# A change to a kernel

A Trainium2 kernel in Tile. Each change is traced through the code before it is run; then its result is given, and at the end why.

## The reference

~~~python
import numpy as np
import jax
import jax.numpy as jnp
def _softmax(x, axis=-1):
    return jax.nn.softmax(x, axis=axis)
def _gelu(x):
    return jax.nn.gelu(x, approximate=True)
def _silu(x):
    return jax.nn.silu(x)
def _sigmoid(x):
    return jax.nn.sigmoid(x)
def _layernorm(x, axis=-1, eps=1e-05):
    m = jnp.mean(x, axis=axis, keepdims=True)
    v = jnp.var(x, axis=axis, keepdims=True)
    return (x - m) / jnp.sqrt(v + eps)
def _scatter_add(tgt, idx, src, axis=0):
    return tgt.at[idx].add(src)
def _segment_sum(src, seg, n):
    return jax.ops.segment_sum(src, seg, n)
kernel_name = 'mk_macaron_d1_jaxref_r8_032874'
def setup_inputs(seed: int=0):
    np.random.seed(seed)
    _w = jnp.asarray
    def _L0_attn_setup():
        import jax, jax.numpy as jnp
        import numpy as np
        BATCH, SEQ, D_MODEL, N_HEADS, D_HEAD = (2, 256, 256, 16, 128)
        ATTN_SCALE = np.sqrt(D_HEAD).astype(np.float32)
        IGNORE = jnp.float32(-100000.0)
        key = jax.random.key(seed)
        ks = jax.random.split(key, 5)
        init = 1.0 / np.sqrt(D_MODEL)
        return {'x': jax.random.normal(ks[0], (BATCH, SEQ, D_MODEL), jnp.float32), 'W_Q': jax.random.normal(ks[1], (N_HEADS, D_MODEL, D_HEAD), jnp.float32) * init, 'W_K': jax.random.normal(ks[2], (N_HEADS, D_MODEL, D_HEAD), jnp.float32) * init, 'W_V': jax.random.normal(ks[3], (N_HEADS, D_MODEL, D_HEAD), jnp.float32) * init, 'W_O': jax.random.normal(ks[4], (N_HEADS, D_HEAD, D_MODEL), jnp.float32) * init, 'b_Q': jnp.zeros((N_HEADS, D_HEAD), jnp.float32), 'b_K': jnp.zeros((N_HEADS, D_HEAD), jnp.float32), 'b_V': jnp.zeros((N_HEADS, D_HEAD), jnp.float32), 'b_O': jnp.zeros((D_MODEL,), jnp.float32)}
    _L0_attn_in = _L0_attn_setup()
    def _L0_ffn_setup():
        import jax, jax.numpy as jnp
        import numpy as np
        H = 256
        E = 8
        TOP_K = 2
        I_MOE = 176
        I_SH = 704
        BS, NT = (2, 64)
        key = jax.random.key(seed)
        ks = jax.random.split(key, 7)
        s = lambda d: (1.0 / np.sqrt(d)).astype(np.float32)
        return {'hidden_states': jax.random.normal(ks[0], (BS, NT, H), jnp.float32), 'gate_w': jax.random.normal(ks[1], (E, H), jnp.float32) * s(H), 'w1': jax.random.normal(ks[2], (E, 2 * I_MOE, H), jnp.float32) * s(H), 'w2': jax.random.normal(ks[3], (E, H, I_MOE), jnp.float32) * s(I_MOE), 'shared_gate_up_w': jax.random.normal(ks[4], (2 * I_SH, H), jnp.float32) * s(H), 'shared_down_w': jax.random.normal(ks[5], (H, I_SH), jnp.float32) * s(I_SH), 'shared_gate_w': jax.random.normal(ks[6], (1, H), jnp.float32) * s(H)}
    _L0_ffn_in = _L0_ffn_setup()
    _d = {'L0_attn_x': _L0_attn_in['x'], 'L0_attn_W_Q': _L0_attn_in['W_Q'], 'L0_attn_W_K': _L0_attn_in['W_K'], 'L0_attn_W_V': _L0_attn_in['W_V'], 'L0_attn_W_O': _L0_attn_in['W_O'], 'L0_attn_b_Q': _L0_attn_in['b_Q'], 'L0_attn_b_K': _L0_attn_in['b_K'], 'L0_attn_b_V': _L0_attn_in['b_V'], 'L0_attn_b_O': _L0_attn_in['b_O'], 'L0_ffn_gate_w': _L0_ffn_in['gate_w'], 'L0_ffn_w1': _L0_ffn_in['w1'], 'L0_ffn_w2': _L0_ffn_in['w2'], 'L0_ffn_shared_gate_up_w': _L0_ffn_in['shared_gate_up_w'], 'L0_ffn_shared_down_w': _L0_ffn_in['shared_down_w'], 'L0_ffn_shared_gate_w': _L0_ffn_in['shared_gate_w']}
    _x0 = _d['L0_attn_x']
    _d['L0_attn_x'] = jax.random.normal(jax.random.fold_in(jax.random.key(seed), 1), (4, 256, 256), dtype=_x0.dtype)
    del _x0
    return _d
def reference(L0_attn_x, L0_attn_W_Q, L0_attn_W_K, L0_attn_W_V, L0_attn_W_O, L0_attn_b_Q, L0_attn_b_K, L0_attn_b_V, L0_attn_b_O, L0_ffn_gate_w, L0_ffn_w1, L0_ffn_w2, L0_ffn_shared_gate_up_w, L0_ffn_shared_down_w, L0_ffn_shared_gate_w):
    def _L0_attn_ref(x, W_Q, W_K, W_V, W_O, b_Q, b_K, b_V, b_O):
        import jax, jax.numpy as jnp
        import numpy as np
        BATCH, SEQ, D_MODEL, N_HEADS, D_HEAD = (2, 256, 256, 16, 128)
        ATTN_SCALE = np.sqrt(D_HEAD).astype(np.float32)
        IGNORE = jnp.float32(-100000.0)
        q = jnp.einsum('bpd,hde->bphe', x, W_Q) + b_Q
        k = jnp.einsum('bpd,hde->bphe', x, W_K) + b_K
        v = jnp.einsum('bpd,hde->bphe', x, W_V) + b_V
        scores = jnp.einsum('bqhe,bkhe->bhqk', q, k) / ATTN_SCALE
        S = x.shape[1]
        causal = jnp.tril(jnp.ones((S, S), bool))
        scores = jnp.where(causal, scores, IGNORE)
        attn = jax.nn.softmax(scores, axis=-1)
        z = jnp.einsum('bkhe,bhqk->bqhe', v, attn)
        out = jnp.einsum('bqhe,hed->bqd', z, W_O) + b_O
        return out
    def _L0_ffn_ref(hidden_states, gate_w, w1, w2, shared_gate_up_w, shared_down_w, shared_gate_w):
        import jax, jax.numpy as jnp
        import numpy as np
        H = 256
        E = 8
        TOP_K = 2
        I_MOE = 176
        I_SH = 704
        BS, NT = (2, 64)
        bs, nt, h = hidden_states.shape
        x = hidden_states.reshape(-1, h)
        T = x.shape[0]
        gu = x @ shared_gate_up_w.T
        g, u = jnp.split(gu, 2, axis=-1)
        shared = jax.nn.silu(g) * u @ shared_down_w.T
        shared = jax.nn.sigmoid(x @ shared_gate_w.T) * shared
        logits = x @ gate_w.T
        probs = jax.nn.softmax(logits.astype(jnp.float32), axis=-1)
        top_w, top_i = jax.lax.top_k(probs, TOP_K)
        top_w = top_w / jnp.sum(top_w, axis=-1, keepdims=True)
        combine = jnp.zeros((T, E), top_w.dtype).at[jnp.arange(T)[:, None], top_i].set(top_w)
        gu_e = jnp.einsum('th,eih->tei', x, w1)
        ge, ue = jnp.split(gu_e, 2, axis=-1)
        he = jax.nn.silu(ge) * ue
        ye = jnp.einsum('tei,ehi->teh', he, w2)
        out = jnp.einsum('teh,te->th', ye, combine.astype(x.dtype)) + shared
        return out.reshape(bs, nt, h)
    x = L0_attn_x
    x = x + 0.5 * _L0_ffn_ref(_layernorm(x, axis=-1), L0_ffn_gate_w, L0_ffn_w1, L0_ffn_w2, L0_ffn_shared_gate_up_w, L0_ffn_shared_down_w, L0_ffn_shared_gate_w)
    x = x + _L0_attn_ref(_layernorm(x, axis=-1), L0_attn_W_Q, L0_attn_W_K, L0_attn_W_V, L0_attn_W_O, L0_attn_b_Q, L0_attn_b_K, L0_attn_b_V, L0_attn_b_O)
    x = x + 0.5 * _L0_ffn_ref(_layernorm(x, axis=-1), L0_ffn_gate_w, L0_ffn_w1, L0_ffn_w2, L0_ffn_shared_gate_up_w, L0_ffn_shared_down_w, L0_ffn_shared_gate_w)
    return x
_drawn_inputs = setup_inputs
def setup_inputs(seed=0):
    import zlib
    import numpy as np
    out = dict(_drawn_inputs(seed))
    spreads = {'L0_attn_b_Q': (0.0, 0.1),
     'L0_attn_b_K': (0.0, 0.1),
     'L0_attn_b_V': (0.0, 0.1),
     'L0_attn_b_O': (0.0, 0.1)}
    factors = {}
    for name, (base, spread) in spreads.items():
        noise = np.random.default_rng([zlib.crc32(name.encode()), seed]).standard_normal(out[name].shape)
        drawn = base * np.exp(spread * noise) if base else spread * noise
        out[name] = jnp.asarray(drawn.astype(out[name].dtype))
    for name, factor in factors.items():
        out[name] = (out[name] * factor).astype(out[name].dtype)
    return out
~~~

## The kernel

This version passes the check below.

~~~python
import math
from contextlib import ExitStack
import concourse.bass as bass
import concourse.tile as tile
from concourse import mybir
from concourse.masks import make_identity
from concourse._compat import with_exitstack
F32 = mybir.dt.float32
F32R = mybir.dt.float32r
BF16 = mybir.dt.bfloat16
I32 = mybir.dt.int32
AF = mybir.ActivationFunctionType
ALU = mybir.AluOpType
AX = mybir.AxisListType
P = 128
B, S, D = 4, 256, 256
H, DH = 16, 128
E, IM, ISH = 8, 176, 704
NT = B * S // P
TPB = 4
NB = NT // TPB
TB = TPB * P
DC = D // P
GU = 2 * IM
REST = IM - P
HALF = 64
NSC = ISH // P
GH = 2
NG = H // GH
SLOT_TILES = 2 * NT + E - 1
NEG = -1.0e30
LN_EPS = 1e-5
SCALE = 1.0 / math.sqrt(DH)
CONSTS = {
    "ident": P, "before": P, "iota": P, "mask": 3 * P, "rank": NT * E, "thr": E * NT,
    "edge": SLOT_TILES + 1, "tok": 2 * NT,
}
@with_exitstack
def tile_macaron(
    ctx: ExitStack,
    tc: tile.TileContext,
    x,
    w_route,
    w_gu,
    w_down,
    w_sgu,
    w_sdown,
    w_heads,
    b_qkv,
    b_o,
    consts,
    out,
):
    nc = tc.nc
    const = ctx.enter_context(tc.tile_pool(name="const", bufs=1))
    work = ctx.enter_context(tc.tile_pool(name="work", bufs=2))
    small = ctx.enter_context(tc.tile_pool(name="small", bufs=1))
    psum = ctx.enter_context(tc.tile_pool(name="psum", bufs=2, space=bass.MemoryType.PSUM))
    dram = ctx.enter_context(tc.tile_pool(name="dram", bufs=1, space=bass.MemoryType.DRAM))
    def ps_a(name):
        return psum.tile([P, 512], F32, tag="a", name=name, bufs=4)
    def ps_b(name):
        return psum.tile([P, 512], F32, tag="b", name=name)
    def ps_c(name):
        return psum.tile([P, 512], F32, tag="c", name=name)
    normed = dram.tile([B * S, D], F32, name="normed")
    results = dram.tile([SLOT_TILES * P, D], F32, name="results")
    def keep(name, shape, dtype=F32):
        return const.tile(list(shape), dtype, tag=name, name=name)
    def carve(area, start, shape, dtype=None):
        size = math.prod(shape)
        if dtype == BF16:
            size //= 2
        v = area[:, start : start + size]
        if dtype is not None:
            v = v.bitcast(dtype)
        if len(shape) == 2:
            v = v.rearrange("p (a b) -> p a b", b=shape[1])
        elif len(shape) == 3:
            v = v.rearrange("p (a b c) -> p a b c", b=shape[1], c=shape[2])
        return v
    W = DC * GH * DH
    m = {}
    def area(name, phase, size, dtype):
        return work.tile([P, size], dtype, tag=name, name=f"{name}_{phase}", bufs=1)
    def area_a(phase):
        t = area("area_a", phase, E * DC * GU, F32R)
        if phase != 2:
            m["w1lo"] = t.rearrange("p (e i) -> p e i", e=E)
            m["w1lo_flat"] = t
            return
        m["wqk0"] = [[carve(t, (q * 2 + i) * W, [DC, GH * DH]) for i in range(2)] for q in range(2)]
        m["wo"] = [carve(t, (4 + i) * W, [GH, D]) for i in range(2)]
        m["wv"] = [carve(t, (6 + i) * W, [DC, GH * DH]) for i in range(2)]
        m["z"] = [[carve(t, 8 * W + i * TB, [TB]) for i in range(2)]]
    def area_b(phase):
        t1 = area("area_b1", phase, 6 * TB, F32R)
        t2 = area("area_b2", phase, 5 * TB, F32 if phase == 2 else F32R)
        if phase != 2:
            m["hid"] = [carve((t1, t2)[i // 6], i % 6 * TB, [TB]) for i in range(11)]
            return
        m["wqk1"] = [[carve(t1, (q * 2 + i) * W, [DC, GH * DH]) for i in range(2)] for q in range(2)]
        m["z"].append([carve(t1, 4 * W + i * TB, [TB]) for i in range(2)])
        m["v"] = [carve(t2, 2 * b * TB, [TPB, GH * DH]) for b in range(2)]
        m["aT"] = [carve(t2, 4 * TB, [3 * P])]
    def area_c(phase):
        t1 = area("area_c1", phase, 2688, F32 if phase == 2 else F32R)
        t2 = area("area_c2", phase, 1536, F32)
        if phase == 2:
            m["q"] = [carve(t1, b * TB, [TB]) for b in range(2)]
            m["k"] = [carve(t1, (2 + b) * TB, [TB]) for b in range(2)]
            m["aT"].append(carve(t1, 4 * TB, [3 * P]))
            m["s"] = [carve(t2, b * 3 * P, [3, P]) for b in range(4)]
            return
        m["xgT"] = [[carve(t1, (b * 2 + i) * D, [DC, P]) for i in range(2)] for b in range(3)]
        m["hT"] = [carve(t1, 1536 + b * 384, [2, P]) for b in range(3)]
        m["hL"] = [carve(t1, 1536 + b * 384 + 256, [P]) for b in range(3)]
        m["xg"] = [carve(t2, b * D, [D]) for b in range(4)]
        m["y"] = [carve(t2, 1024 + b * D, [D]) for b in range(2)]
        J = SLOT_TILES
        m["past"] = carve(t2, 0, [2 * NT, J + 1])
        m["here"] = carve(t2, 2 * NT * (J + 1), [2, 2 * NT, J], BF16)
        m["at"] = carve(t2, 1024, [2, NT, E])
    xt = [keep(f"x{blk}", [P, TPB, D]) for blk in range(NB)]
    def load_x(blk, t0, t1):
        rows = slice((blk * TPB + t0) * P, (blk * TPB + t1) * P)
        nc.sync.dma_start(xt[blk][:, t0:t1, :], x[rows, :].rearrange("(t p) d -> p t d", p=P))
    cst = keep("cst", [P, sum(CONSTS.values())])
    part, at = {}, 0
    for name, size in CONSTS.items():
        part[name] = cst[:, at : at + size]
        at += size
    ident = part["ident"]
    mask = part["mask"].rearrange("p (b k) -> p b k", k=P)
    rank = part["rank"].rearrange("p (t e) -> p t e", e=E)
    thr = part["thr"].rearrange("p (e j) -> p e j", e=E)
    tok = part["tok"].rearrange("p (i t) -> p i t", i=2)
    def split(raw, hi, lo, lo_eng=None):
        nc.scalar.copy(hi, raw)
        (lo_eng or nc.vector).tensor_tensor(lo, raw, hi, ALU.subtract)
    def staged(name, shape, src, queue):
        t = work.tile(shape, F32, tag="stage", name=name, bufs=3)
        queue.dma_start(t, src)
        return t
    half = keep("half", [P, TPB])
    nc.gpsimd.memset(half, -0.5)
    wr = [keep(f"wr{i}", [P, DC, P], F32R) for i in range(2)]
    for i in range(2):
        nc.gpsimd.memset(wr[i].bitcast(F32), 0.0)
    def router_weights():
        raw = staged("wr_raw", [P, DC, E + 1], w_route, nc.sync)
        split(raw, wr[0][:, :, : E + 1], wr[1][:, :, : E + 1])
    wsgu = [keep(f"wsgu{i}", [P, 11, DC, P], F32R) for i in range(2)]
    def sgu_weights(c):
        n = slice(c, min(c + 2, 11))
        raw = staged(f"sgu{c}", [P, n.stop - n.start, DC, P], w_sgu[:, n], nc.sync)
        split(raw, wsgu[0][:, n], wsgu[1][:, n])
    wsdown = [keep(f"wsdown{i}", [P, NSC + 1, D], F32R) for i in range(2)]
    def sdown_weights(c):
        n = slice(c, c + 2)
        raw = staged(f"sdown{c}", [P, 2, D], w_sdown[:, n], nc.sync)
        split(raw, wsdown[0][:, n], wsdown[1][:, n])
    one8 = keep("one8", [P, E])
    nc.gpsimd.memset(one8, 1.0)
    ones = keep("ones", [P, P], BF16)
    nc.gpsimd.memset(ones, 1.0)
    hid = [keep(f"hid{i}", [P, 2 * P]) for i in range(2)]
    for t in hid:
        nc.gpsimd.memset(t[:, P:], 0.0)
    w1hi = keep("w1hi", [P, E, DC * GU], F32R)
    w2 = [keep(f"w2{i}", [P, E, 2, D], F32R) for i in range(2)]
    before = keep("before", [P, P], BF16)
    def gu_weights(n, e, lo_eng):
        raw = staged(f"w1_{n}_{e}", [P, DC * GU], w_gu[:, e, :], nc.sync)
        if n == 1:
            nc.scalar.copy(w1hi[:, e], raw)
        lo_eng.tensor_tensor(m["w1lo"][:, e], raw, w1hi[:, e], ALU.subtract)
    def down_weights(e, lo_eng):
        raw = staged(f"w2_{e}", [P, 2, D], w_down[e], nc.sync)
        split(raw, w2[0][:, e], w2[1][:, e], lo_eng)
    def passes(ps, ws, xs, start, stop):
        for i, (a, b) in enumerate(((0, 0), (0, 1), (1, 0))):
            nc.tensor.matmul(ps, ws[a], xs[b], start=start and i == 0, stop=stop and i == 2)
    xT = [[keep(f"xT{blk}{i}", [P, DC, TB], F32R) for i in range(2)] for blk in range(NB)]
    xn = {}
    mvs, rss = {}, {}
    def stats(blk, n, tt):
        nm = f"{n}_{blk}"
        if tt == 0:
            mvs[blk] = small.tile([P, TPB, 2], F32, tag="mv", name=f"mv_{nm}", bufs=2)
        st = small.tile([P, 6], F32, tag="st", name=f"st_{nm}_{tt}", bufs=4)
        nc.vector.bn_stats(st, xt[blk][:, tt, :])
        return lambda: nc.vector.bn_aggr(mvs[blk][:, tt, :], st)
    def root(blk, n):
        rss[blk] = rs = small.tile([P, TPB], F32, tag="rs", name=f"rs_{n}_{blk}", bufs=2)
        nc.vector.tensor_scalar(rs, mvs[blk][:, :, 1], LN_EPS, None, ALU.add)
        nc.gpsimd.tensor_tensor(rs, rs, half, ALU.pow)
    def measure(blk, n):
        for f in [stats(blk, n, tt) for tt in range(TPB)]:
            f()
        root(blk, n)
    def norm(blk, n):
        xn[n, blk] = t = work.tile([P, TPB, D], F32, tag="xn", name=f"xn_{n}_{blk}", bufs=1)
        for tt in range(TPB):
            nc.vector.tensor_scalar(
                t[:, tt, :], xt[blk][:, tt, :], mvs[blk][:, tt, 0:1], rss[blk][:, tt : tt + 1],
                ALU.subtract, ALU.mult,
            )
        if n != 2:
            nc.sync.dma_start(
                normed[blk * TB : (blk + 1) * TB, :].rearrange("(t p) d -> p t d", p=P), t
            )
    def turn(blk, n):
        pts = [ps_b(f"lnp_{n}_{blk}_{dc}") for dc in range(DC)]
        for dc in range(DC):
            for tt in range(TPB):
                nc.tensor.transpose(
                    pts[dc][:, tt * P : (tt + 1) * P], xn[n, blk][:, tt, dc * P : (dc + 1) * P], ident
                )
            nc.scalar.copy(xT[blk][0][:, dc, :], pts[dc])
            nc.vector.tensor_tensor(xT[blk][1][:, dc, :], pts[dc], xT[blk][0][:, dc, :], ALU.subtract)
    lg = {}
    lT = {}
    def stat(n, name, shape=(P, NT), dt=F32):
        return small.tile(list(shape), dt, tag=name, name=f"{name}_{n}")
    def logits(blk, n):
        pl = ps_b(f"pl_{n}_{blk}")
        for dc in range(DC):
            passes(pl, [w[:, dc, :] for w in wr], [t[:, dc, :] for t in xT[blk]], dc == 0, dc == DC - 1)
        lT[blk] = work.tile([P, TB], F32, tag="h", name=f"lT_{n}_{blk}")
        nc.vector.tensor_copy(lT[blk][: E + 1, :], pl[: E + 1, :])
    def logits_turn(blk, n):
        if blk == 0:
            lg[n] = stat(n, "lg", (P, NT, E + 1))
        pt = ps_b(f"plt_{n}_{blk}")
        for tt in range(TPB):
            nc.tensor.transpose(
                pt[:, tt * 16 : tt * 16 + E + 1], lT[blk][: E + 1, tt * P : (tt + 1) * P],
                ident[: E + 1, : E + 1],
            )
        nc.vector.tensor_copy(
            lg[n][:, blk * TPB : (blk + 1) * TPB, :],
            pt[:, : TPB * 16].rearrange("p (t e) -> p t e", e=16)[:, :, : E + 1],
        )
    def route(n):
        lo = lg[n][:, :, :E]
        oh = stat(n, "oh", (P, 2, NT, E))
        gates = stat(n, "gates", (P, 3, NT))
        def spread(t):
            return t.unsqueeze(2).to_broadcast([P, NT, E])
        def first_max(src, k, oh_k):
            m = stat(n, f"m{k}")
            nc.vector.tensor_reduce(m, src, AX.X, ALU.max)
            eq = stat(n, "eq", (P, NT, E))
            nc.vector.tensor_tensor(eq, src, spread(m), ALU.is_equal)
            nc.vector.tensor_mul(eq, eq, rank)
            r = stat(n, "r")
            nc.vector.tensor_reduce(r, eq, AX.X, ALU.max)
            nc.vector.tensor_tensor(oh_k, eq, spread(r), ALU.is_equal)
            return m
        m1 = first_max(lo, 1, oh[:, 0])
        rest = stat(n, "rest", (P, NT, E))
        nc.vector.scalar_tensor_tensor(rest, oh[:, 0], -3.0e38, lo, ALU.mult, ALU.add)
        m2 = first_max(rest, 2, oh[:, 1])
        both = stat(n, "both", (P, NT + 1, E), BF16)
        nc.vector.memset(both[:, NT, :], 0.0)
        nc.vector.tensor_tensor(both[:, :NT, :], oh[:, 0], oh[:, 1], ALU.add)
        nc.vector.tensor_sub(gates[:, 0, :], m1, m2)
        nc.vector.tensor_sub(gates[:, 1, :], m2, m1)
        nc.vector.tensor_copy(gates[:, 2, :], lg[n][:, :, E])
        nc.scalar.activation(gates, gates, AF.Tanh, scale=0.5)
        nc.vector.tensor_scalar(gates, gates, 0.25, 0.25, ALU.mult, ALU.add)
        yield gates, None, None
        pr = ps_b(f"pr_{n}")
        nc.tensor.matmul(
            pr[:, : (NT + 1) * E], before, both.rearrange("p t e -> p (t e)"), start=True, stop=False
        )
        for t in range(NT):
            nc.tensor.matmul(
                pr[:, (t + 1) * E : (NT + 1) * E].rearrange("p (t e) -> p t e", e=E),
                ones,
                both[:, t : t + 1, :].to_broadcast([P, NT - t, E]),
                start=False,
                stop=t == NT - 1,
            )
        rk = stat(n, "rk", (P, NT + 1, E))
        nc.vector.tensor_copy(rk, pr[:, : (NT + 1) * E].rearrange("p (t e) -> p t e", e=E))
        more = stat(n, "more", (P, E, NT))
        nc.vector.tensor_tensor(
            more, rk[:, NT, :].unsqueeze(2).to_broadcast([P, E, NT]), thr, ALU.is_gt
        )
        nt_e = stat(n, "nt_e", (P, E))
        nc.vector.tensor_reduce(nt_e, more, AX.X, ALU.add)
        end = stat(n, "end", (P, E))
        nc.vector.tensor_tensor_scan(end, one8, nt_e, 0.0, ALU.mult, ALU.add)
        first = stat(n, "first", (P, E))
        nc.vector.tensor_sub(first, end, nt_e)
        nc.vector.scalar_tensor_tensor(
            rk[:, :NT, :], first.unsqueeze(1).to_broadcast([P, NT, E]), float(P), rk[:, :NT, :],
            ALU.mult, ALU.add,
        )
        atk = m["at"]
        nc.vector.tensor_tensor(
            atk, oh, rk[:, :NT, :].unsqueeze(1).to_broadcast([P, 2, NT, E]), ALU.mult
        )
        slot = stat(n, "slot", (P, 2 * NT))
        nc.vector.tensor_reduce(slot, atk.rearrange("p k t e -> p (k t) e"), AX.X, ALU.add)
        J = SLOT_TILES
        past = m["past"]
        nc.vector.tensor_tensor(
            past,
            slot.unsqueeze(2).to_broadcast([P, 2 * NT, J + 1]),
            part["edge"].unsqueeze(1).to_broadcast([P, 2 * NT, J + 1]),
            ALU.is_ge,
        )
        tiles = stat(n, "tiles", (P, 2 * NT))
        nc.vector.tensor_reduce(tiles, past, AX.X, ALU.add)
        place = stat(n, "place", (P, 2 * NT))
        nc.vector.scalar_tensor_tensor(place, tiles, -float(P), slot, ALU.mult, ALU.add)
        nc.vector.tensor_scalar(place, place, float(P), None, ALU.add)
        yield gates, None, None
        nc.vector.tensor_tensor(past[:, :, :J], past[:, :, :J], past[:, :, 1:], ALU.subtract)
        here = m["here"]
        for i in range(2):
            for k in range(2):
                ts = slice(k * NT, (k + 1) * NT)
                nc.vector.tensor_tensor(
                    here[:, i, ts, :], past[:, ts, :J],
                    tok[:, i, :].unsqueeze(2).to_broadcast([P, NT, J]), ALU.mult,
                )
        lanes = work.tile([P, 2 * NT, P], BF16, tag="xn", name=f"lanes_{n}", bufs=1)
        for k in range(2):
            ts = slice(k * NT, (k + 1) * NT)
            nc.vector.tensor_tensor(
                lanes[:, ts, :],
                place[:, ts].unsqueeze(2).to_broadcast([P, NT, P]),
                part["iota"].unsqueeze(1).to_broadcast([P, NT, P]),
                ALU.is_equal,
            )
        yield gates, None, None
        pi = ps_b(f"pi_{n}")
        for t in range(2 * NT):
            nc.tensor.matmul(
                pi[:, : 2 * J].rearrange("p (i j) -> p i j", i=2),
                lanes[:, t, :], here[:, :, t, :], start=t == 0, stop=t == 2 * NT - 1,
            )
        token = stat(n, "token", (P, J), I32)
        with nc.allow_low_precision("whole numbers below 1024"):
            nc.vector.tensor_reduce(
                token, pi[:, : 2 * J].rearrange("p (i j) -> p j i", i=2), AX.X, ALU.add
            )
        done = stat(n, "done", (1, J, E))
        nc.vector.tensor_scalar(end[0:1], end[0:1], float(P), None, ALU.mult)
        nc.vector.tensor_tensor(
            done, end[0:1].unsqueeze(1).to_broadcast([1, J, E]),
            part["edge"][0:1, :J].unsqueeze(2).to_broadcast([1, J, E]), ALU.is_le,
        )
        ex = stat(n, "ex", (1, J))
        nc.vector.tensor_reduce(ex, done, AX.X, ALU.add)
        expert = stat(n, "expert", (1, J), I32)
        nc.vector.tensor_scalar(expert, ex, float(E - 1), None, ALU.min)
        slot_i = stat(n, "slot_i", (P, 2 * NT), I32)
        nc.vector.tensor_copy(slot_i, slot)
        yield gates, (expert, token), slot_i
    def fetch(j, token):
        nc.gpsimd.indirect_dma_start(
            out=m["xg"][j % 4],
            out_offset=None,
            in_=normed[:, :],
            in_offset=bass.IndirectOffsetOnAxis(ap=token[:, j : j + 1], axis=0),
            bounds_check=B * S - 1,
            oob_is_err=True,
        )
    def expert_a(n, j):
        pt = ps_b(f"pxg_{n}_{j}")
        for dc in range(DC):
            nc.tensor.transpose(
                pt[:, dc * P : (dc + 1) * P], m["xg"][j % 4][:, dc * P : (dc + 1) * P], ident
            )
        pt3 = pt[:, :D].rearrange("p (c t) -> p c t", c=DC)
        t = m["xgT"][j % 3]
        nc.scalar.copy(t[0], pt3)
        nc.vector.tensor_tensor(t[1], pt3, t[0], ALU.subtract)
    w1f = w1hi.rearrange("p e i -> p (e i)")
    w2f = [w.rearrange("p e c d -> p (e c d)") for w in w2]
    chosen = {}
    def expert_b(n, j, expert):
        chosen[j] = e = nc.tensor.value_load(expert[0:1, j : j + 1], min_val=0, max_val=E - 1)
        pg = ps_a(f"pg_{n}_{j}")
        for dc in range(DC):
            cols = bass.ds(e * (DC * GU) + dc * GU, GU)
            passes(
                pg[:, :GU], [t[:, dc, :] for t in m["xgT"][j % 3]], [w1f[:, cols], m["w1lo_flat"][:, cols]],
                dc == 0, dc == DC - 1,
            )
        sl = work.tile([P, IM], F32, tag="sl", name=f"sl_{n}_{j}")
        nc.scalar.activation(sl, pg[:, :IM], AF.Silu)
        h = hid[j % 2]
        nc.vector.tensor_mul(h[:, :P], sl[:, :P], pg[:, IM : IM + P])
        nc.vector.tensor_mul(
            h[:, P:].rearrange("p (i r) -> p i r", i=2)[:, :, :REST],
            sl[:, P:].unsqueeze(1).to_broadcast([P, 2, REST]),
            pg[:, IM + P : GU].unsqueeze(1).to_broadcast([P, 2, REST]),
        )
    def expert_c(n, j):
        ph = ps_c(f"ph_{n}_{j}")
        for c in range(2):
            nc.tensor.transpose(
                ph[:, c * P : (c + 1) * P], hid[j % 2][:, c * P : (c + 1) * P], ident
            )
        t = m["hT"][j % 3]
        nc.scalar.copy(t.rearrange("p c t -> p (c t)"), ph[:, : 2 * P])
        nc.vector.tensor_tensor(m["hL"][j % 3], ph[:, :P], t[:, 0, :], ALU.subtract)
        nc.vector.tensor_tensor(t[HALF:, 1, :], ph[HALF:, P : 2 * P], t[HALF:, 1, :], ALU.subtract)
    def expert_d(n, j):
        e = chosen[j]
        py = ps_a(f"py_{n}_{j}")
        at = [bass.ds(e * (2 * D) + c * D, D) for c in range(2)]
        t = m["hT"][j % 3]
        passes(py[:, :D], (t[:, 0, :], m["hL"][j % 3]), [w[:, at[0]] for w in w2f], True, False)
        for i in range(2):
            nc.tensor.matmul(py[:, :D], t[:, 1, :], w2f[i][:, at[1]], start=False, stop=i == 1)
        nc.scalar.copy(m["y"][j % 2], py[:, :D])
        nc.sync.dma_start(results[j * P : (j + 1) * P, :], m["y"][j % 2])
    back = {}
    def fetch_back(t, n, slot):
        for k in range(2):
            if t < 2:
                g = m["xg"][2 * t + k]
            else:
                g = work.tile([P, D], F32, tag="back", name=f"back_{n}_{t}_{k}", bufs=4)
            back[t, k] = g
            nc.gpsimd.indirect_dma_start(
                out=g,
                out_offset=None,
                in_=results[:, :],
                in_offset=bass.IndirectOffsetOnAxis(
                    ap=slot[:, k * NT + t : k * NT + t + 1], axis=0
                ),
                bounds_check=SLOT_TILES * P - 1,
                oob_is_err=True,
            )
    def combine(t, gates):
        xx = xt[t // TPB][:, t % TPB, :]
        for k in range(2):
            nc.vector.scalar_tensor_tensor(
                xx, back[t, k], gates[:, k, t : t + 1], xx, ALU.mult, ALU.add
            )
    def shared_up(blk, n):
        xs = xT[blk]
        for i, c in enumerate((NSC, *range(NSC))):
            nm = f"{n}_{blk}_{c}"
            last = c == NSC
            ps = []
            for k in range(1 if last else 2):
                p = ps_a(f"psh_{nm}_{k}")
                for dc in range(DC):
                    passes(
                        p, [w[:, 2 * c + k, dc, :] for w in wsgu], [t[:, dc, :] for t in xs],
                        dc == 0, dc == DC - 1,
                    )
                ps.append(p)
                if k == 0 and not last:
                    yield
            h = work.tile([P, TB], F32, tag="h", name=f"h_{nm}")
            hi = m["hid"][0 if last else 2 * c + 1]
            if last:
                up = slice(HALF, P)
                nc.scalar.activation(h[up], ps[0][:HALF], AF.Silu)
                nc.vector.tensor_mul(h[up], h[up], ps[0][up])
                nc.vector.tensor_copy(hi[up], h[up])
                nc.scalar.copy(hi[:HALF], hi[up])
                nc.vector.tensor_tensor(hi[up], h[up], hi[up], ALU.subtract)
            else:
                nc.scalar.activation(h, ps[0], AF.Silu)
                nc.vector.tensor_mul(h, h, ps[1])
                split(h, hi, m["hid"][2 * c + 2])
            yield
    def shared_down(blk, n, tt, gates):
        cols = slice(tt * P, (tt + 1) * P)
        po = ps_c(f"pso_{n}_{blk}_{tt}")
        for i in range(2):
            nc.tensor.matmul(
                po[:, :D], m["hid"][0][:, cols], wsdown[i][:, NSC, :], start=i == 0, stop=False
            )
        for c in range(NSC):
            passes(
                po[:, :D], [t[:, cols] for t in m["hid"][2 * c + 1 : 2 * c + 3]],
                [w[:, c, :] for w in wsdown], False, c == NSC - 1,
            )
        xx = xt[blk][:, tt, :]
        t = blk * TPB + tt
        nc.vector.scalar_tensor_tensor(xx, po[:, :D], gates[:, 2, t : t + 1], xx, ALU.mult, ALU.add)
    bqkv = keep("bqkv", [P, 3, H])
    bq, bk, bv = (bqkv[:, i, :] for i in range(3))
    bo = keep("bo", [P, D])
    def biases():
        nc.sync.dma_start(bqkv, b_qkv)
        nc.sync.dma_start(bo, b_o.partition_broadcast(P))
    raws = {}
    def load_head(g, name):
        raws[name] = staged(f"w{name}_raw{g}", [P, 2, GH * DH], w_heads[g, "qkvo".index(name)], nc.sync)
    def split_head(g, name):
        w = {"q": m[f"wqk{g % 2}"][0], "k": m[f"wqk{g % 2}"][1], "v": m["wv"], "o": m["wo"]}[name]
        split(raws[name], w[0], w[1], nc.gpsimd)
    units = [(g, blk, j) for g in range(NG) for blk in range(NB) for j in range(GH)]
    def project(i, name):
        g, blk, j = units[i]
        h = g * GH + j
        w = m[f"wqk{g % 2}"]["qk".index(name)]
        pp = ps_a(f"p{name}_{blk}_{h}")
        for dc in range(DC):
            passes(
                pp, [t[:, dc, j * DH : (j + 1) * DH] for t in w], [t[:, dc, :] for t in xT[blk]],
                dc == 0, dc == DC - 1,
            )
        if name == "q":
            nc.scalar.activation(m["q"][i % 2], pp, AF.Identity, bias=bq[:, h : h + 1])
        else:
            nc.vector.tensor_scalar(m["k"][i % 2], pp, bk[:, h : h + 1], None, ALU.add)
    def values(i, b):
        g, blk, _ = units[i]
        pv = ps_a(f"pv_{blk}_{g}_{b}")
        for k in range(2):
            cols = slice((2 * b + k) * P, (2 * b + k + 1) * P)
            for dc in range(DC):
                passes(
                    pv[:, k * GH * DH : (k + 1) * GH * DH], [t[:, dc, cols] for t in xT[blk]],
                    [w[:, dc, :] for w in m["wv"]], dc == 0, dc == DC - 1,
                )
        nc.scalar.copy(
            m["v"][i // GH % 2][:, 2 * b : 2 * b + 2, :], pv.rearrange("p (t e) -> p t e", t=2)
        )
    sums = {}
    def scores(i, b):
        o = b * S
        nm = f"{i}_{b}"
        q, k = m["q"][i % 2], m["k"][i % 2]
        ps = ps_b(f"ps_{nm}")
        nc.tensor.matmul(ps[:, 0:P], q[:, o : o + P], k[:, o : o + P], start=True, stop=True)
        nc.tensor.matmul(ps[:, P : 3 * P], q[:, o + P : o + S], k[:, o : o + S], start=True, stop=True)
        s = m["s"][(2 * i + b) % 4]
        flat = s.rearrange("p b k -> p (b k)")
        mflat = mask.rearrange("p b k -> p (b k)")
        mx = small.tile([P, 2], F32, tag="mx", name=f"mx_{nm}", bufs=4)
        parts = (slice(0, P), slice(P, 3 * P))
        for r, cols in enumerate(parts):
            nc.vector.tensor_tensor_reduce(
                out=flat[:, cols], in0=ps[:, cols], in1=mflat[:, cols], scale=1.0, scalar=NEG,
                op0=ALU.add, op1=ALU.max, accum_out=mx[:, r : r + 1],
            )
        nc.vector.tensor_scalar(mx, mx, -SCALE, None, ALU.mult)
        sums[b] = sm = small.tile([P, 2], F32, tag="sums", name=f"sums_{nm}", bufs=4)
        for r, cols in enumerate(parts):
            nc.scalar.activation(
                flat[:, cols], flat[:, cols], AF.Exp, bias=mx[:, r : r + 1], scale=SCALE,
                accum_out=sm[:, r : r + 1],
            )
    def soften(i, b):
        flat = m["s"][(2 * i + b) % 4].rearrange("p b k -> p (b k)")
        nc.vector.reciprocal(sums[b], sums[b])
        for r, cols in enumerate((slice(0, P), slice(P, 3 * P))):
            nc.vector.tensor_scalar(flat[:, cols], flat[:, cols], sums[b][:, r : r + 1], None, ALU.mult)
    def turn_scores(i, b):
        pt = ps_c(f"pt_{i}_{b}")
        for r in range(3):
            nc.tensor.transpose(pt[:, r * P : (r + 1) * P], m["s"][(2 * i + b) % 4][:, r, :], ident)
        a = m["aT"][b]
        if b == 0:
            nc.scalar.copy(a, pt[:, : 3 * P])
        else:
            nc.vector.tensor_copy(a, pt[:, : 3 * P])
    def weigh(i):
        g, blk, j = units[i]
        h = g * GH + j
        pz = ps_a(f"pz_{i}")
        v = m["v"][i // GH % 2]
        for b in range(2):
            o = b * S
            a = m["aT"][b]
            vs = [v[:, 2 * b + k, j * DH : (j + 1) * DH] for k in range(2)]
            nc.tensor.matmul(pz[:, o : o + S], vs[0], a[:, : 2 * P], start=True, stop=False)
            nc.tensor.matmul(pz[:, o + P : o + S], vs[1], a[:, 2 * P :], start=False, stop=True)
        zi = m["z"][j]
        nc.scalar.activation(zi[0], pz, AF.Identity, bias=bv[:, h : h + 1])
        nc.vector.scalar_tensor_tensor(zi[1], pz, bv[:, h : h + 1], zi[0], ALU.add, ALU.subtract)
    def project_out(i, b):
        g, blk, _ = units[i]
        po = ps_a(f"po_{blk}_{g}_{b}")
        for k in range(2):
            cols = slice((2 * b + k) * P, (2 * b + k + 1) * P)
            for j in range(GH):
                passes(
                    po[:, k * D : (k + 1) * D], [t[:, cols] for t in m["z"][j]],
                    [w[:, j, :] for w in m["wo"]], j == 0, j == GH - 1,
                )
        xx = xt[blk][:, 2 * b : 2 * b + 2, :].rearrange("p t d -> p (t d)")
        nc.vector.tensor_add(xx, po, xx)
    def attention_step(i, extra=()):
        extra = dict(extra)
        def do(k):
            for f in extra.get(k, ()):
                f()
        j = units[i][2]
        nxt = i + 1 if i + 1 < len(units) else None
        scores(i, 0)
        scores(i, 1)
        do(0)
        if nxt:
            project(nxt, "q")
        soften(i, 0)
        do(1)
        if nxt:
            project(nxt, "k")
        soften(i, 1)
        do(2)
        def others(b):
            if j == 0 and i > 0:
                project_out(i - 2, b)
            elif j == 1 and nxt:
                values(nxt, b)
        others(0)
        turn_scores(i, 0)
        turn_scores(i, 1)
        do(3)
        others(1)
        do(4)
        weigh(i)
        do(5)
    def add_bo(blk):
        nc.vector.tensor_add(xt[blk], xt[blk], bo.unsqueeze(1).to_broadcast([P, TPB, D]))
    def up_then_down(blk, n, state):
        yield from shared_up(blk, n)
        for tt in range(TPB):
            shared_down(blk, n, tt, state["gates"])
            yield
    def weave(main, steps, plan):
        for i in range(steps):
            if next(main, main) is main:
                break
            for f in plan.get(i, ()):
                f()
    def ffn(n, ahead, plan, tail_plan):
        state = {}
        def routing():
            if "steps" not in state:
                state["steps"] = route(n)
            state["gates"], tiles, state["slot"] = next(state["steps"])
            if tiles:
                state["expert"], state["token"] = tiles
        def first_fetches():
            for j in range(4):
                fetch(j, state["token"])
        act = {
            "measure": lambda blk: measure(blk, n),
            "norm": lambda blk: norm(blk, n),
            "turn": lambda blk: turn(blk, n),
            "logits": lambda blk: logits(blk, n),
            "lturn": lambda blk: logits_turn(blk, n),
            "route": lambda _: routing(),
            "fetch": lambda _: first_fetches(),
            "a": lambda j: expert_a(n, j),
        }
        def planned(plan):
            return {
                k: [f if callable(f) else (lambda f=f: act[f[0]](f[1])) for f in fs]
                for k, fs in plan.items()
            }
        count = 11 + TPB
        weave(up_then_down(0, n, state), count, planned(plan))
        rest = up_then_down(1, n, state)
        weave(rest, ahead, {k - count: v for k, v in planned(plan).items()})
        J = SLOT_TILES
        for j in range(J + 2):
            if j + 4 < J:
                fetch(j + 4, state["token"])
            if j < J:
                expert_b(n, j, state["expert"])
            if 1 <= j <= J:
                expert_c(n, j - 1)
            if j + 2 < J:
                expert_a(n, j + 2)
            if j >= 2:
                expert_d(n, j - 2)
        weave(rest, count, tail_plan(state))
    def also(plan, more):
        for k, fs in more:
            plan.setdefault(k, []).extend(fs)
        return plan
    def heads(g, *names):
        return [lambda n=n: load_head(g, n) for n in names]
    def splits(g, *names):
        return [lambda n=n: split_head(g, n) for n in names]
    for area_x in (area_a, area_b, area_c):
        area_x(1)
    load_x(0, 0, 2)
    load_x(0, 2, 4)
    measure(0, 1)
    nc.sync.dma_start(cst[:, :P], consts[:, :P])
    sgu_weights(10)
    router_weights()
    norm(0, 1)
    sgu_weights(0)
    load_x(1, 0, 4)
    nc.sync.dma_start(cst[:, P:], consts[:, P:])
    turn(0, 1)
    def tail1(state):
        gates, slot = state["gates"], state["slot"]
        def come(t):
            combine(t, gates)
            stats(t // TPB, 2, t % TPB)()
        state1.update(state, come=come)
        area_a(2)
        for t in range(TPB):
            fetch_back(t, 1, slot)
        return {
            0: heads(0, "q", "k", "v"),
            1: splits(0, "q"),
            2: splits(0, "k"),
            3: [lambda: come(0), *splits(0, "v"), *heads(0, "o")],
            5: [lambda: come(1)],
            6: splits(0, "o"),
            7: [lambda: come(2)],
            8: [lambda: come(3), lambda: root(0, 2)],
            9: [lambda: [fetch_back(TPB + t, 1, slot) for t in range(TPB)], lambda: norm(0, 2)],
            10: [lambda: turn(0, 2)],
        }
    state1 = {}
    plan = {
        0: [("measure", 1)],
        1: [lambda: sgu_weights(2), ("norm", 1)],
        2: [("turn", 1), ("logits", 0)],
        3: [lambda: sgu_weights(4), ("lturn", 0)],
        4: [("logits", 1)],
        5: [lambda: sgu_weights(6), ("lturn", 1)],
        6: [("route", 0), lambda: nc.vector.tensor_copy(before, part["before"])],
        7: [lambda: sgu_weights(8)],
        8: [("route", 0), lambda: sdown_weights(4)],
        9: [("route", 0), lambda: sdown_weights(0)],
        10: [lambda: sdown_weights(2)],
        12: [("route", 0), ("fetch", 0), biases],
        16: [("a", 0)],
        17: [("a", 1)],
    }
    also(plan, [(3 + e, [lambda e=e: gu_weights(1, e, nc.gpsimd)]) for e in range(E)])
    also(plan, [(8 + e, [lambda e=e: down_weights(e, nc.vector)]) for e in range(E)])
    ffn(1, 3, plan, tail1)
    area_b(2)
    area_c(2)
    project(0, "q")
    project(0, "k")
    values(0, 0)
    for tt in range(TPB):
        state1["come"](TPB + tt)
    root(1, 2)
    values(0, 1)
    last = len(units) - 1
    for i in range(last + 1):
        g, r = divmod(i, 4)
        extra = {}
        if i == 0:
            extra = {1: [lambda: norm(1, 2)], 3: [lambda: turn(1, 2)], 5: [lambda: add_bo(0)]}
        if i == 1:
            extra = {5: [lambda: add_bo(1)]}
        if g + 1 < NG:
            also(extra, {
                0: [(2, heads(g + 1, "q", "k")), (5, splits(g + 1, "q"))],
                1: [(2, splits(g + 1, "k")), (5, heads(g + 1, "v"))],
                2: [(2, splits(g + 1, "v"))],
                3: [],
            }[r])
        if g > 0 and r == 0:
            also(extra, [(4, heads(g, "o"))])
        if g > 0 and r == 1:
            also(extra, [(1, splits(g, "o"))])
        if i == last:
            extra = {
                2: [lambda: measure(0, 3)], 4: [lambda: norm(0, 3)], 5: [lambda: turn(0, 3)]
            }
        attention_step(i, extra)
    for b in range(2):
        project_out(last - 1, b)
    for area_x in (area_a, area_b, area_c):
        area_x(3)
    def tail3(state):
        gates, slot = state["gates"], state["slot"]
        def finish(t):
            combine(t, gates)
            if t < TPB:
                write(t)
        for t in range(NT):
            fetch_back(t, 3, slot)
        return {
            3: [lambda: finish(0)],
            5: [lambda: finish(1)],
            7: [lambda: finish(2)],
            8: [lambda: finish(3)],
            9: [lambda: finish(4)],
            10: [lambda: write(4), lambda: finish(5)],
            11: [lambda: write(5), lambda: finish(6)],
            12: [lambda: write(6), lambda: finish(7)],
            13: [lambda: write(7)],
        }
    def write(t):
        nc.sync.dma_start(out[t * P : (t + 1) * P, :], xt[t // TPB][:, t % TPB, :])
    plan = {
        0: [("measure", 1)],
        1: [("logits", 0)],
        2: [("norm", 1)],
        3: [("lturn", 0)],
        4: [("turn", 1)],
        5: [("logits", 1)],
        6: [("lturn", 1)],
        7: [("route", 0)],
        9: [("route", 0)],
        10: [("route", 0)],
        13: [("route", 0), ("fetch", 0)],
        15: [("a", 0), ("a", 1)],
    }
    also(plan, [(e, [lambda e=e: gu_weights(3, e, nc.gpsimd)]) for e in range(E)])
    ffn(3, 1, plan, tail3)
def kernel(**inputs):
    import numpy as np
    import concourse.bacc as bacc
    from concourse.bass_utils import run_bass_kernel_spmd
    a = {n.removeprefix("L0_"): np.asarray(v) for n, v in inputs.items()}
    w1 = a["ffn_w1"].transpose(2, 0, 1)
    w1 = w1.reshape(DC, P, E, GU).transpose(1, 2, 0, 3)
    sgu = a["ffn_shared_gate_up_w"]
    g, u = sgu[:ISH], sgu[ISH:]
    n = NSC * P
    chunks = np.stack([g[:n].reshape(NSC, P, D), u[:n].reshape(NSC, P, D)], axis=1)
    sgu = np.concatenate([chunks.reshape(2 * n, D), g[n:], u[n:]], axis=0)
    sgu = sgu.reshape(2 * NSC + 1, P, DC, P).transpose(3, 0, 2, 1)
    route = np.concatenate([a["ffn_gate_w"], a["ffn_shared_gate_w"]], axis=0)
    w2 = a["ffn_w2"].transpose(0, 2, 1)
    rest = np.pad(w2[:, P:], ((0, 0), (0, HALF - REST), (0, 0)))
    down = np.stack([w2[:, :P], np.concatenate([rest, rest], axis=1)], axis=2)
    sdown = a["ffn_shared_down_w"].T
    sdown = np.concatenate([sdown, sdown[n:]], axis=0).reshape(NSC + 1, P, D).transpose(1, 0, 2)
    heads = [
        a[f"attn_W_{n}"].reshape(NG, GH, DC, P, DH).transpose(0, 3, 2, 1, 4).reshape(NG, P, DC, GH * DH)
        for n in "QKV"
    ]
    heads.append(a["attn_W_O"].reshape(NG, GH, DH, D).transpose(0, 2, 1, 3))
    heads = np.stack(heads, axis=1)
    arrays = {
        "x": a["attn_x"].reshape(B * S, D),
        "w_route": route.T.reshape(DC, P, E + 1).transpose(1, 0, 2),
        "w_gu": w1.reshape(P, E, DC * GU),
        "w_down": down,
        "w_sgu": sgu,
        "w_sdown": sdown,
        "w_heads": heads,
        "b_qkv": np.stack([a[f"attn_b_{n}"].T for n in "QKV"], axis=1),
        "b_o": a["attn_b_O"],
    }
    row = np.arange(P)
    consts = {
        "ident": np.eye(P),
        "before": row[:, None] < row[None, :],
        "iota": np.tile(row, (P, 1)),
        "mask": np.concatenate([NEG * (row[:, None] < row[None, :] - o) for o in (0, P, 0)], axis=1),
        "rank": np.tile(E - np.arange(E), (P, NT)),
        "thr": np.tile(P * np.arange(NT), (P, E)),
        "edge": np.tile(P * np.arange(SLOT_TILES + 1), (P, 1)),
        "tok": np.concatenate([row[:, None].repeat(NT, axis=1), np.tile(P * np.arange(NT), (P, 1))], axis=1),
    }
    arrays["consts"] = np.concatenate([consts[n] for n in CONSTS], axis=1).astype(np.float32)
    arrays = {f"in_{n}": np.ascontiguousarray(v) for n, v in arrays.items()}
    nc = bacc.Bacc("TRN2", target_bir_lowering=False, num_devices=1)
    args = [
        nc.dram_tensor(n, v.shape, mybir.dt.from_np(v.dtype), kind="ExternalInput").ap()
        for n, v in arrays.items()
    ]
    out = nc.dram_tensor("out", (B * S, D), F32, kind="ExternalOutput").ap()
    with tile.TileContext(nc) as tc:
        tile_macaron(tc, *args, out)
    r = run_bass_kernel_spmd(nc, [arrays], core_ids=[0])
    return r.results[0]["out"].reshape(B, S, D)
~~~

## The check

Each version is built for the chip and then run in the instruction-level simulator with its race detector on. The run must end, and the outputs must be finite and agree with the reference within bounds. A version can fail by a data race, a semaphore race, a deadlock, NaN or inf, wrong values, a read of memory that it has not written, or a refusal by the build. The simulator fills memory that was never written with NaN and refuses most reads of bytes that still belong to an earlier tile. Tile gives a tile its slot at its first write; tiles of one tag take their slots in the order in which the code first writes them, while other ready work may be reordered; a deadlock over slots is found when the kernel is built. The race detector takes semaphore waits and drains, with what follows from them, as order. Queue order serves between TensorE's matmuls and transposes, except in the row-tile case below; on another engine it does not order a compute instruction's write after an earlier compute instruction's read, whatever the distance. It also counts as data races, when nothing orders them, two engines on one PSUM bank and 32-partition quadrant, reads included; two matmuls from different row tiles of one tiling mode into one bank and quadrant; and two Pool instructions in which different Q7 cores both read or both write the same 16 partitions, the cores being counted from each operand's start partition. A wait on an engine's compute instruction covers its earlier compute instructions. Most reads of SBUF or PSUM bytes last written under another tensor's name are refused, padding included.

## Change 1, to the kernel above

~~~diff
--- before.py
+++ after.py
@@ -385,7 +385,12 @@
     w2f = [w.rearrange("p e c d -> p (e c d)") for w in w2]
     chosen = {}
     def expert_b(n, j, expert):
-        chosen[j] = e = nc.tensor.value_load(expert[0:1, j : j + 1], min_val=0, max_val=E - 1)
+        if j % 4 == 0:
+            n4 = min(4, SLOT_TILES - j)
+            _, vals = nc.values_load_multi_w_load_instructions(expert[0:1, j : j + n4], engines=[mybir.EngineType.PE], min_val=0, max_val=E - 1)
+            for k in range(n4):
+                chosen[j + k] = vals[k]
+        e = chosen[j]
         pg = ps_a(f"pg_{n}_{j}")
         for dc in range(DC):
             cols = bass.ds(e * (DC * GU) + dc * GU, GU)
@@ -755,6 +760,8 @@
     root(1, 2)
     values(0, 1)
     last = len(units) - 1
+    attn_order = tc.manual_schedule(engines={mybir.EngineType.PE, mybir.EngineType.DVE, mybir.EngineType.Activation})
+    attn_order.__enter__()
     for i in range(last + 1):
         g, r = divmod(i, 4)
         extra = {}
@@ -778,6 +785,7 @@
                 2: [lambda: measure(0, 3)], 4: [lambda: norm(0, 3)], 5: [lambda: turn(0, 3)]
             }
         attention_step(i, extra)
+    attn_order.__exit__(None, None, None)
     for b in range(2):
         project_out(last - 1, b)
     for area_x in (area_a, area_b, area_c):
@@ -817,8 +825,8 @@
         13: [("route", 0), ("fetch", 0)],
         15: [("a", 0), ("a", 1)],
     }
-    also(plan, [(e, [lambda e=e: gu_weights(3, e, nc.gpsimd)]) for e in range(E)])
-    ffn(3, 1, plan, tail3)
+    also(plan, [(3 + e, [lambda e=e: gu_weights(3, e, nc.gpsimd)]) for e in range(E)])
+    ffn(3, 3, plan, tail3)
 def kernel(**inputs):
     import numpy as np
     import concourse.bacc as bacc
~~~

### Trace

1. The hunks in order.
   - Hunk 1, `expert_b`: one `value_load` per slot tile becomes a grouped load of up to four entries of `expert` into PE values, held in `chosen`. No PSUM bank or pool tag changes.
   - Hunks 2 and 3: `tc.manual_schedule` is entered before the attention loop and left after it, for PE, DVE and Activation. No buffer changes; the order of instructions on three engines does.
   - Hunk 4, second feed-forward: `gu_weights(3, e, ...)` moves from plan keys 0..7 to 3..10, and `ffn(3, 1, ...)` becomes `ffn(3, 3, ...)`. It touches tag "stage", `w1lo`, and how many steps of `rest` run before the experts.

2. Hunk 1, indices. `SLOT_TILES = 2 * NT + E - 1` = 16 + 8 - 1 = 23. At j=0, `n4` is 4 and columns 0..3 are read. At j=12, columns 12..15. At j=20, `min(4, 3)` = 3 and columns 20..22 are read. `expert` is `(1, J)` with J=23, wholly written by `nc.vector.tensor_scalar(expert, ex, float(E - 1), None, ALU.min)`. The bounds 0 and E-1 are those of the old load. Every read is in bounds.

3. Hunk 1, lifetimes. Does a group overwrite a value still needed? `expert_d(n, j - 2)` reads `chosen[j - 2]`. At loop j=4 the group 4..7 is loaded, then `expert_d` uses entry 2; at j=5 it uses entry 3. Six values are live at once, under distinct keys. `chosen` is refilled from j=0 in the second feed-forward, after the first has finished its loop at j=24. The register allocator's limit and the helper's body are not printed; nothing printed shows a fault, and the two-part return matches the unpacking only as far as the call shows.

4. Hunks 2 and 3, can code order on three engines close a cycle? A cycle needs a slot whose release lies later in code than the next tile of its tag.
   - Tag "b": `scores(i, 0)` and `scores(i, 1)` take two banks, read by DVE inside each call. At i=0, `turn(1, 2)` takes two more at `do(3)`, after those reads.
   - Tag "c": `turn_scores` takes two and copies each out at once.
   - Tag "a", four buffers: `project`, `values`, `project_out` and `weigh` each evacuate in the same call.
   - Tag "stage", three buffers: at r=0 with g>0, q and k load at hook 2 and o at hook 4. That is three, and q is split at hook 5. At r=1, o is split at hook 1 and k at hook 2, then v loads at hook 5. No fourth is live.
   - Tags "mx" and "sums" have four buffers and two tiles per unit, all used in that unit.

5. The same, for shared views. At unit i=2 (j=0), `project_out(0, b)` reads `z` for the pair 0,1, and `weigh(2)` writes `z[0]` after it in code. At the last unit, i=31, `measure(0, 3)` at hook 2 reads `xt[0]`, whose last addition is `project_out(28, b)` in unit 30, earlier in code. `norm(0, 3)` needs tag "xn", whose earlier tile `xn[2, 1]` was last read by `turn(1, 2)` at unit 0. All waits point backwards, so no cycle shows.

6. Hunk 4, the moved weight keys. Keys 3..10 lie under `count = 11 + TPB` = 15, so they run in the first `weave`. All eight `w1lo` parts are therefore written before `expert_b` starts. `w1hi` is kept from feed-forward 1, since only `n == 1` copies it. The move closes.

7. Hunk 4, the argument `ahead`. `shared_up` yields once for the chunk `c == NSC` and twice for each of `NSC` = 704 // 128 = 5 chunks: 11 yields. `up_then_down` adds `TPB` = 4. The total is 15 for block 1.
   `weave(rest, ahead, ...)` now consumes 3. Key 15 becomes 0, so `("a", 0), ("a", 1)` still run at its first trip, after the fetches at key 13. After three yields the generator stands after chunk c=0, with no tile in `ps` left half used.

8. Hunk 4, what is left for the tail? `weave(rest, count, tail_plan(state))` finds 15 - 3 = 12 yields left. The loop is:
   `if next(main, main) is main: break`
   then `for f in plan.get(i, ()): f()`.
   Trips i=0..11 each get a yield and run their hooks. At i=12 the generator resumes after its last `shared_down`, ends, and `next` returns the default `main`. The break comes before `plan.get(12)`. Before the change `ahead` was 1, 14 yields were left, and trips 0..13 ran.

9. Which hooks does `tail3` put at 12 and 13?
   `12: [lambda: write(6), lambda: finish(7)],`
   `13: [lambda: write(7)],`
   Neither is reached. Trip 11 runs `write(5), finish(6)`, so tile 6 is combined but not stored, and tile 7 is neither combined nor stored. `finish` itself writes only under `if t < TPB`, which is t=0..3. No other line writes `out`: `write` is called only from `tail3`.

10. Does `tail1` lose hooks in the same way? Its call is `ffn(1, 3, ...)`, and its greatest key is 10, below 12. It loses none, so the fault is confined to the last tail.

11. What does the check see? `out[t * P : (t + 1) * P, :]` for t=6 and 7 covers rows 768..1023, all of batch 3. `out` is a fresh `ExternalOutput` DRAM tensor, and nothing initialises it in the kernel. Memory that was never written is NaN in the simulator, so the returned array is not finite. No kernel instruction reads those rows, so a refused read is not the expected symptom. Were the host to hand over zeroed memory, the result would be finite but wrong.
    The gathers for t=7 still run through `fetch_back`. Their "back" tiles simply go unread, and their slots wait only on the combines of t=5, which run at trip 10.

12. Weighing. The dropped stores occur on every schedule and follow from plain counting in Python. The grouped load and the manual order show no fault in the printed lines, though their builder side is unseen. The forecast is that the run ends and a quarter of the output was never written, showing as NaN.

Verdict before the run: it produces NaN or inf (chance of passing: 2 in 100).

### Result

The version produced NaN or inf.

~~~text
output 0 (4, 256, 256): relative error nan (under 2e-2 is asked for); farthest at (3, 0, 0): nan for 4.94468879699707; 65536 of 262144 elements are not finite
~~~

## Trying a fix

Steps 8, 9 and 11 found it: the 65536 non-finite elements of 262144 are 256 rows of 256, rows 768..1023, and (3, 0, 0) is row 768. A repair must store tiles 6 and 7 by trip 11; keeping `ffn(3, 3, ...)`, `tail3` key 11 can hold them.

~~~diff
--- before.py
+++ after.py
@@ -806,7 +806,5 @@
             9: [lambda: finish(4)],
             10: [lambda: write(4), lambda: finish(5)],
-            11: [lambda: write(5), lambda: finish(6)],
-            12: [lambda: write(6), lambda: finish(7)],
-            13: [lambda: write(7)],
+            11: [lambda: write(5), lambda: finish(6), lambda: write(6), lambda: finish(7), lambda: write(7)],
         }
     def write(t):
~~~

With three yields spent, trips 8 to 11 follow `shared_down` for tiles 4 to 7, so at trip 11 every addition to tiles 6 and 7 precedes its store. The four "back" buffers are still released by combines in ascending order, and no tile is added. `tail1` ends at key 10. The remaining risk is a wrong value elsewhere that the NaN hid, since the message gives no finite error; nothing in the code points to one. Chance of passing: 94 in 100.

The patched version passed the check.

The pass confirms that the missing stores were the fault and that no wrong value lay behind the NaN; the patched version was not run on a chip. The patch cures it: both tiles are combined and stored, and all hunks stay. It gives up the spread of those hooks over trips 11 to 13, since 12 yields leave no trip 12 or 13. Storing by trip 11 was not the only possible repair: the same calls placed after `ffn(3, 3, ...)` would run too. `tail1` needs no mending. The grouped load and `manual_schedule` were not tested alone.

## Why change 1 failed

The rule lies in `weave`: a hook runs only when `next` has still given a yield for its trip, so the greatest key of a tail plan, whose later keys no further `weave` takes up, must be below the number of yields left. `ahead` spends from the same generator as the tail. Before the change, 14 yields against a greatest key of 13 left no room to spare. The stores are absent from the program itself, so a chip would also return a quarter of `out` unwritten; not run.

The trace in hindsight. Steps 8 and 9 decided it, and step 11 foretold what the message would show; all three hold. The result confirms the NaN over the zeroed-memory alternative in step 11.

Step 3 left the load helper and the register limit open because their bodies are not printed. The failing run ended and the patched version passed with the grouped load and the manual order in place, so neither stopped this kernel. The trace named no second fault, and the patched version showed none.

To carry over. When a change advances a generator further before a hook-driven tail, recount the yields that remain and compare them with the greatest key of the tail plan, because hooks beyond the last yield vanish without an error.
